# A change to a kernel

A Trainium2 kernel in Tile for eight cores. Each change is traced through the code before it is run; then its result is given, and at the end why.

## The inputs

From the reference program:

~~~python
kernel_name = 'mk_conv_preact_d4_conv_nchw8_8ea6ff'
~~~

The reference program's inputs, by name, type and shape, before any split over the cores:

~~~text
x: bfloat16 [8192, 8, 16, 16]
L0_conv_core0: bfloat16 [1, 8, 8, 8]
L0_conv_core1: bfloat16 [8, 16, 16, 8]
L0_conv_core2: bfloat16 [8, 16, 16, 1]
L0_conv_bias: bfloat16 [8, 16, 16]
L1_conv_lin_w: bfloat16 [8, 8, 9]
L1_conv_lin_b: bfloat16 [8, 8]
L1_conv_gamma: bfloat16 [8]
L1_conv_beta: bfloat16 [8]
L3_conv_lin_w: bfloat16 [8, 8, 9]
L3_conv_lin_b: bfloat16 [8, 8]
L3_conv_gamma: bfloat16 [8]
L3_conv_beta: bfloat16 [8]
~~~

## The kernel

This version passes the check below.

~~~python
import numpy as np
import ml_dtypes
import concourse.bass as bass
from concourse import mybir
from concourse.replica_groups import get_cc_xor_peer_info
BF = mybir.dt.bfloat16
F32 = mybir.dt.float32
A = mybir.AluOpType
AF = mybir.ActivationFunctionType
AX = mybir.AxisListType
P = 128
NT = 8
FEAT = 2048
NSB = 3
GN_EPS = 1e-5
BN_EPS = 1e-5
BN_N = 8192 * 256
GROUP = [list(range(8))]
def input_shard_spec():
    return {"x": (("core_a", "core_b", "hbm"), None, None, None)}
def _blur_matrix():
    co = np.arange(7, dtype=np.float64) - 3.0
    g = np.exp(-(co ** 2) / (2.0 * 1.5 ** 2))
    k2 = np.outer(g, g)
    k2 = (k2 / k2.sum()).astype(np.float32)
    m = np.zeros((16, 16, 16, 16), np.float32)
    for h in range(16):
        for w in range(16):
            for i in range(7):
                for j in range(7):
                    hh, ww = h + i - 3, w + j - 3
                    if 0 <= hh < 16 and 0 <= ww < 16:
                        m[hh, ww, h, w] = k2[i, j]
    return m.reshape(256, 256)
def kernel(tc, ins, outs):
    nc = tc.nc
    bf16 = ml_dtypes.bfloat16
    x = ins["x"].rearrange("(t p) c h w -> t p (c h w)", p=P)
    out = outs[0].rearrange("(r t p) c h w -> r t p (c h w)", r=8, p=P)
    gm = _blur_matrix()
    ident_np = np.eye(P, dtype=np.float32)
    pidx = np.arange(P)
    big = np.concatenate([gm[0:P, 0:176], gm[P:256, 80:256], -ident_np], axis=1).astype(bf16)
    mk2 = (pidx[:, None] % 16 == np.arange(16)[None]).astype(np.float32)
    mdh = [((pidx[:, None] % 16) - np.arange(16)[None] == d).astype(np.float32) for d in (-1, 0, 1)]
    msk = np.concatenate([mk2] + mdh, axis=1).astype(np.float32)
    idn_d = nc.inline_tensor(ident_np.astype(bf16), name="k_idn")
    big_d = nc.inline_tensor(big, name="k_big")
    rep_d = nc.inline_tensor((pidx[None] // 16 == np.arange(8)[:, None]).astype(bf16), name="k_rep")
    msk_d = nc.inline_tensor(msk, name="k_msk")
    PSUM = bass.MemoryType.PSUM
    ts = bass.ts
    with tc.tile_pool(name="const", bufs=1) as const, \
         tc.tile_pool(name="res", bufs=1) as res, \
         tc.tile_pool(name="small", bufs=4) as small:
        X = [res.tile([P, FEAT], BF, name=f"X{t}") for t in range(NT)]
        YA = res.tile([P, NT, FEAT], BF, name="YA")
        Y = [YA[:, t, :] for t in range(NT)]
        c1s = const.tile([P, P], BF, name="c1s")
        c2s = const.tile([8, 256], BF, name="c2s")
        c0s = const.tile([64, 8], BF, name="c0s")
        IDT = const.tile([P, P], BF, name="IDT")
        BIG = const.tile([P, 480], BF, name="BIG")
        MSK = const.tile([P, 64], F32, name="MSK")
        BI = const.tile([P, FEAT], BF, name="BI")
        nc.sync.dma_start(out=c1s[:], in_=ins["L0_conv_core1"].rearrange("a n m b -> (a n) (m b)"))
        nc.scalar.dma_start(out=IDT[:], in_=idn_d[:])
        nc.scalar.dma_start(out=c2s[:], in_=ins["L0_conv_core2"].rearrange("b n m o -> b (n m o)"))
        nc.scalar.dma_start(out=c0s[:], in_=ins["L0_conv_core0"].rearrange("o n m b -> (o n m) b"))
        nc.sync.dma_start(out=X[0][:], in_=x[0])
        nc.scalar.dma_start(out=MSK[:], in_=msk_d[:])
        for t in range(1, NT):
            nc.sync.dma_start(out=X[t][:], in_=x[t])
        nc.gpsimd.dma_start(out=BI[:], in_=ins["L0_conv_bias"].rearrange("c h w -> (c h w)").partition_broadcast(P))
        lw8 = const.tile([8, 2, 72], BF, name="lw8")
        REP = const.tile([8, P], BF, name="REP")
        gbb = const.tile([P, 4, 8], BF, name="gbb")
        nc.gpsimd.dma_start(out=lw8[:, 0, :], in_=ins["L1_conv_lin_w"].rearrange("i o k -> i (o k)"))
        nc.gpsimd.dma_start(out=REP[:], in_=rep_d[:])
        nc.gpsimd.dma_start(out=lw8[:, 1, :], in_=ins["L3_conv_lin_w"].rearrange("i o k -> i (o k)"))
        for i, nm_ in enumerate(("L1_conv_gamma", "L1_conv_beta", "L3_conv_gamma", "L3_conv_beta")):
            nc.gpsimd.dma_start(out=gbb[:, i, :], in_=ins[nm_][:].partition_broadcast(P))
        nc.gpsimd.dma_start(out=BIG[:], in_=big_d[:])
        GBF = const.tile([P, 4, 8], F32, name="GBF")
        nc.gpsimd.tensor_copy(GBF[:], gbb[:])
        GB = {ly: GBF[:, 2 * i:2 * i + 2, :].rearrange("p a c -> p (a c)") for i, ly in enumerate(("L1", "L3"))}
        L = {}
        IDN = IDT[:]
        NEGI = BIG[:, 352:480]
        BLUR = [(BIG[:, 0:176], 0), (BIG[:, 176:352], 80)]
        ones = const.tile([P, P], F32, name="ones")
        nc.vector.memset(ones[:], 1.0)
        mhalf = const.tile([P, 8], F32, name="mhalf")
        nc.vector.memset(mhalf[:], -0.5)
        onesb = const.tile([P, 1], BF, name="onesb")
        nc.vector.memset(onesb[:], 1.0)
        TW = {}
        def conv_weights(ly):
            TW[ly] = const.tile([P, 8, 16, 3], BF, name=f"TW{ly}")
            for dwo in range(3):
                acc = small.tile([P, 8, 16], F32, name="twacc", bufs=2)
                for dh in range(3):
                    lw = L[ly][:, :, dh * 3 + 2 - dwo].unsqueeze(2).to_broadcast([P, 8, 16])
                    mk = MSK[:, 16 + dh * 16:32 + dh * 16].unsqueeze(1).to_broadcast([P, 8, 16])
                    if dh == 0:
                        nc.gpsimd.tensor_tensor(acc[:], lw, mk, A.mult)
                    else:
                        tmp = small.tile([P, 8, 16], F32, name="twtmp", bufs=2)
                        nc.gpsimd.tensor_tensor(tmp[:], lw, mk, A.mult)
                        nc.gpsimd.tensor_tensor(acc[:] if dh < 2 else TW[ly][:, :, :, dwo], acc[:], tmp[:], A.add)
        def gn_scalars(src):
            st = small.tile([P, 4, 6], F32, name="gst")
            mv = small.tile([P, 4, 2], F32, name="gmv")
            for g in range(4):
                nc.vector.bn_stats(st[:, g, :], src[:, ts(g, 512)])
            for g in range(4):
                nc.vector.bn_aggr(mv[:, g, :], st[:, g, :])
            rs = small.tile([P, 4], F32, name="grs")
            nm = small.tile([P, 4], F32, name="gnm")
            nc.vector.tensor_scalar(rs[:], mv[:, :, 1], GN_EPS, None, A.add)
            nc.gpsimd.tensor_tensor(rs[:], rs[:], mhalf[:, 0:4], A.pow)
            nc.vector.tensor_scalar(nm[:], mv[:, :, 0], -1.0, None, A.mult)
            return rs, nm
        def normalize(dst, src, engs):
            rs, nm = gn_scalars(src)
            for g in range(4):
                engs[g].tensor_scalar(dst[:, ts(g, 512)], src[:, ts(g, 512)],
                                      nm[:, g:g + 1], rs[:, g:g + 1], A.add, A.mult)
        def transpose_strided(gT, g, pst):
            gv = g.rearrange("p (q w) -> p q w", w=16)
            for hf in range(2):
                tp = pst.tile([P, 8, P], BF, name="tp")
                for k in range(8):
                    nc.tensor.transpose(tp[:, k, :], gv[:, :, hf * 8 + k], IDN)
                nc.scalar.activation(gT[:, hf * 8:hf * 8 + 8, :], tp[:], AF.Copy)
        def conv(ps, gT, tw, b):
            acc = ps.tile([P, 512], F32, name="acc")
            av = acc[:].rearrange("p (q w) -> p q w", w=16)
            twv = tw[:].rearrange("p c h d -> p (c h) d")
            for w in range(16):
                lo, hi = max(w - 1, 0), min(w + 1, 15)
                nc.tensor.matmul(av[:, :, lo:hi + 1], lhsT=gT[:, w, :],
                                 rhs=twv[:, ts(b, 32), lo - w + 1:hi - w + 2],
                                 start=(w == 0), stop=(w == 15), skip_group_check=True)
            return acc
        def bn_affine(tot, ly, name):
            ab = const.tile([P, 16], F32, name=name)
            mean = const.tile([P, 16], F32, name=name + "m")
            var = const.tile([P, 8], F32, name=name + "v")
            nc.vector.tensor_scalar(mean[:], tot, 1.0 / BN_N, None, A.mult)
            nc.vector.tensor_tensor(var[:], mean[:, 0:8], mean[:, 0:8], A.mult)
            nc.vector.tensor_tensor(var[:], mean[:, 8:16], var[:], A.subtract)
            nc.vector.tensor_scalar(var[:], var[:], BN_EPS, None, A.add)
            nc.gpsimd.tensor_tensor(var[:], var[:], mhalf[:], A.pow)
            nc.vector.tensor_tensor(ab[:, 0:8], var[:], GB[ly][:, 0:8], A.mult)
            nc.vector.tensor_tensor(var[:], mean[:, 0:8], ab[:, 0:8], A.mult)
            nc.vector.tensor_tensor(ab[:, 8:16], GB[ly][:, 8:16], var[:], A.subtract)
            return ab
        def bn_exchange(cc, sem, part, name, gat, ps):
            loc = ps.tile([P, 512], F32, name="acc")
            nc.tensor.matmul(loc[0:1, 0:16], lhsT=ones[:, 0:1], rhs=part, start=True, stop=True)
            mine = const.tile([1, 16], F32, name=name + "mine")
            nc.vector.tensor_copy(mine[:], loc[0:1, 0:16])
            inc = cc.remote_dma_broadcast_einops(gat[:], mine[:], remote_sem=sem, repeat="R p f -> S p (R f)")
            cc.wait_inc(sem, inc, acquire=[gat[:]])
            tot = ps.tile([P, 512], F32, name="acc")
            nc.tensor.matmul(tot[:, 0:P], lhsT=ones[0:1, :], rhs=gat[:], start=True, stop=True)
            red = const.tile([P, 16], F32, name=name + "red")
            nc.vector.tensor_reduce(red[:], tot[:, 0:P].rearrange("p (r f) -> p f r", r=8), axis=AX.X, op=A.add)
            return red
        def evac(k, dst, src):
            if k % 2:
                nc.vector.tensor_copy(dst, src)
            else:
                nc.scalar.activation(dst, src, AF.Copy)
        bst = const.tile([P, NT, 4, 6], F32, name="bst")
        with tc.tile_pool(name="wp", bufs=1) as wp, \
             tc.tile_pool(name="rot", bufs=2) as rot, \
             tc.tile_pool(name="ps1", bufs=5, space=PSUM) as ps, \
             tc.tile_pool(name="pst1", bufs=3, space=PSUM) as pst:
            W = wp.tile([P, 16, FEAT], BF, name="W")
            Wv = W[:].rearrange("p (m0 f) n -> p m0 f n", f=2)
            c1T = const.tile([8, 16, P], BF, name="c1T")
            for hf in range(2):
                tp = pst.tile([P, 8, P], BF, name="tp")
                for k in range(8):
                    m = hf * 8 + k
                    nc.tensor.transpose(tp[0:8, k, :], c1s[:, m * 8:m * 8 + 8], IDN)
                evac(hf, c1T[:, hf * 8:hf * 8 + 8, :], tp[0:8])
            D = YA[:, 2:4, :].rearrange("p a (n m q) -> p (a n) m q", m=16, q=16)
            for i in range(8):
                acc = ps.tile([P, 512], F32, name="acc")
                for j in range(2):
                    nc.tensor.matmul(acc[:, ts(j, 256)], lhsT=c1T[:, 2 * i + j, :], rhs=c2s[:], start=True, stop=True)
                evac(i, D[:, :, 2 * i:2 * i + 2, :].rearrange("p n m q -> p m n q"),
                     acc[:].rearrange("p (m n q) -> p m n q", m=2, n=16))
            c0r = const.tile([64, 8, 16], BF, name="c0r")
            nc.vector.tensor_copy(c0r[:], c0s[:].unsqueeze(2).to_broadcast([64, 8, 16]))
            acc = ps.tile([P, 512], F32, name="acc")
            nc.tensor.matmul(acc[:, 0:64], lhsT=c0r[:].rearrange("p a b -> p (a b)"), rhs=IDN[0:64, 0:64], start=True, stop=True)
            C0B = const.tile([P, 8, 16, 8], BF, name="C0B")
            for n1 in range(16):
                nc.vector.tensor_scalar(C0B[:, :, n1, :], acc[:, 0:64].rearrange("p (n m) -> p m n", m=8),
                                        MSK[:, n1:n1 + 1], None, A.mult)
            C0f = C0B[:].rearrange("p a b c -> p (a b c)")
            def s0_norm(t):
                g = rot.tile([P, FEAT], BF, name="g")
                normalize(g, X[t], [nc.gpsimd] * 4)
                nc.gpsimd.tensor_tensor(X[t][:], X[t][:], BI[:], A.add)
                return g
            def s0_trans(g):
                gT = rot.tile([P, 16, P], BF, name="gT")
                for hf in range(2):
                    tp = pst.tile([P, 8, P], BF, name="tp")
                    for k in range(8):
                        nc.tensor.transpose(tp[:, k, :], g[:, ts(hf * 8 + k, P)], IDN)
                    nc.scalar.activation(gT[:, hf * 8:hf * 8 + 8, :], tp[:], AF.Copy)
                return gT
            def s0_mm(t, gT):
                xv = X[t][:].rearrange("p (n0 n1 n2) -> p n2 n1 n0", n0=8, n1=16)
                for q in range(4):
                    acc = ps.tile([P, 512], F32, name="acc")
                    for kt in range(16):
                        nc.tensor.matmul(acc[:], lhsT=gT[:, kt, :], rhs=W[:, kt, ts(q, 512)], start=(kt == 0), stop=(kt == 15))
                    dst = xv[:, q * 4:q * 4 + 4]
                    nc.vector.tensor_tensor(dst, acc[:].rearrange("p (n2 n1 n0) -> p n2 n1 n0", n1=16, n0=8), dst, A.add)
            def s1_norm(t):
                g1 = rot.tile([P, FEAT], BF, name="g1")
                normalize(g1, X[t], [nc.gpsimd, nc.vector, nc.gpsimd, nc.vector])
                return g1
            def s1_conv(t, g1):
                gT1 = rot.tile([P, 16, P], BF, name="gT1")
                transpose_strided(gT1, g1[:], pst)
                for b in range(4):
                    acc = conv(ps, gT1, TW["L1"], b)
                    nc.vector.bn_stats(bst[:, t, b, :], acc[:].rearrange("p (c f) -> p f c", c=2))
                    nc.scalar.activation(Y[t][:, ts(b, 512)], acc[:], AF.Copy)
            acc = ps.tile([P, 512], F32, name="acc")
            nc.tensor.matmul(acc[:, 0:144], lhsT=REP[:], rhs=lw8[:].rearrange("p a b -> p (a b)"), start=True, stop=True)
            LW = const.tile([P, 2, 8, 9], BF, name="LW")
            nc.vector.tensor_copy(LW[:].rearrange("p a o k -> p (a o k)"), acc[:, 0:144])
            L["L1"], L["L3"] = LW[:, 0], LW[:, 1]
            g = s0_norm(0)
            k = 0
            for n2 in range(16):
                for hf in range(2):
                    for mh in range(2):
                        acc = ps.tile([P, 512], F32, name="acc")
                        nc.tensor.matmul(acc[:], lhsT=D[:, n2, hf * 8:hf * 8 + 8, :].rearrange("p m q -> p (m q)"),
                                         rhs=C0f[:, ts(mh, 512)], start=True, stop=True)
                        evac(k, Wv[:, mh * 4:mh * 4 + 4, hf, ts(n2, P)], acc[:].rearrange("p (m n) -> p m n", m=4))
                        k += 1
            gT = s0_trans(g)
            conv_weights("L1")
            g1 = None
            for t in range(NT):
                s0_mm(t, gT)
                if t + 1 < NT:
                    g = s0_norm(t + 1)
                    gT = s0_trans(g)
                if t > 0:
                    s1_conv(t - 1, g1)
                g1 = s1_norm(t)
            conv_weights("L3")
            s1_conv(NT - 1, g1)
        bsv = bst[:].rearrange("p t b (c s) -> p t (b c) s", s=3)
        bmean, bm2 = bsv[:, :, :, 1], bsv[:, :, :, 2]
        part = const.tile([P, 16], F32, name="part1")
        sq = const.tile([P, NT, 8], F32, name="sq1")
        nc.vector.tensor_tensor(sq[:], bmean, bmean, A.mult)
        nc.vector.scalar_tensor_tensor(sq[:], sq[:], 256.0, bm2, A.mult, A.add)
        nc.vector.tensor_reduce(part[:, 8:16], sq[:].rearrange("p t c -> p c t"), axis=AX.X, op=A.add)
        nc.vector.tensor_reduce(part[:, 0:8], bmean.rearrange("p t c -> p c t"), axis=AX.X, op=A.add)
        nc.vector.tensor_scalar(part[:, 0:8], part[:, 0:8], 256.0, None, A.mult)
        gat1 = const.tile([1, P], F32, name="gat1")
        with tc.tile_pool(name="s2", bufs=2, reuse_waits="tile") as s2, \
             tc.tile_pool(name="psg", bufs=1, space=PSUM, reuse_waits="tile") as psg, \
             tc.tile_pool(name="pst2", bufs=2, space=PSUM, reuse_waits="tile") as pst, \
             tc.tile_pool(name="ps2", bufs=4, space=PSUM, reuse_waits="tile") as ps:
            with tc.collective(replica_groups=GROUP, shared_outs=[gat1[:]], sems=1) as cc:
                red = bn_exchange(cc, cc.sems[0], part[:], "b1", gat1, ps)
            ab1 = bn_affine(red[:], "L1", "ab1")
            CA = psg.tile([P, 512], F32, name="CA")
            CB = psg.tile([P, 512], F32, name="CB")
            def gn_tail(st, dst, src, eng):
                mv = small.tile([P, 4, 2], F32, name="gmv")
                for g in range(4):
                    nc.vector.bn_aggr(mv[:, g, :], st[:, g, :])
                rs = small.tile([P, 4], F32, name="grs")
                nm = small.tile([P, 4], F32, name="gnm")
                nc.vector.tensor_scalar(rs[:], mv[:, :, 1], GN_EPS, None, A.add)
                nc.gpsimd.tensor_tensor(rs[:], rs[:], mhalf[:, 0:4], A.pow)
                nc.vector.tensor_scalar(nm[:], mv[:, :, 0], -1.0, None, A.mult)
                for g in range(4):
                    eng.tensor_scalar(dst[:, ts(g, 512)], src[:, ts(g, 512)],
                                      nm[:, g:g + 1], rs[:, g:g + 1], A.add, A.mult)
            def prep(t, M):
                r = s2.tile([P, FEAT], BF, name="r")
                st = small.tile([P, 4, 6], F32, name="gst")
                for g in range(4):
                    for c in (2 * g, 2 * g + 1):
                        nc.scalar.activation(r[:, ts(c, 256)], Y[t][:, ts(c, 256)], AF.Relu,
                                             scale=ab1[:, c:c + 1], bias=ab1[:, 8 + c:9 + c])
                    nc.vector.tensor_tensor(X[t][:, ts(g, 512)], X[t][:, ts(g, 512)], r[:, ts(g, 512)], A.add)
                    nc.vector.bn_stats(st[:, g, :], X[t][:, ts(g, 512)])
                    if g < 3:
                        yield
                gn_tail(st, M, X[t], nc.vector)
                nc.vector.tensor_scalar(M[:], M[:], 0.0, 1.0, A.max, A.min)
                yield
            def iterate(t, M, Mn, it):
                if it:
                    st = small.tile([P, 4, 6], F32, name="gst")
                for hf in range(2):
                    tp = pst.tile([P, 8, P], BF, name="tp")
                    for k in range(8):
                        nc.tensor.transpose(tp[:, k, :], M[:, ts(hf * 8 + k, P)], IDN)
                    MT = s2.tile([P, 8, P], BF, name=f"MT{it}")
                    MS = s2.tile([P, 8, P], BF, name=f"MS{it}")
                    if it == 0:
                        nc.vector.tensor_copy(MT[:], tp[:])
                    else:
                        nc.scalar.activation(MT[:], tp[:], AF.Copy)
                    nc.scalar.activation(MS[:], tp[:], AF.Square)
                    for pr in range(2):
                        qq = hf * 2 + pr
                        cols = ts(qq, 512)
                        f = ps.tile([P, 512], F32, name="acc")
                        l = ps.tile([P, 512], F32, name="acc")
                        for dst, src in ((f, MT), (l, MS)):
                            for k in range(4):
                                rhs, o = BLUR[k % 2]
                                o += (k // 2) * 256
                                nc.tensor.matmul(dst[:, o:o + 176], lhsT=src[:, pr * 4 + k, :], rhs=rhs,
                                                 start=(k == 0), stop=False, skip_group_check=True)
                        f2 = s2.tile([P, 512], BF, name="f2", bufs=4)
                        nc.scalar.activation(f2[:], f[:], AF.Square)
                        nc.tensor.matmul(l[:], lhsT=NEGI, rhs=f2[:], start=False, stop=True, skip_group_check=True)
                        nc.tensor.matmul(f[:], lhsT=NEGI, rhs=M[:, cols], start=False, stop=True, skip_group_check=True)
                        e = s2.tile([P, 512], BF, name="e", bufs=4)
                        nc.scalar.activation(e[:], l[:], AF.Exp, scale=-10.0)
                        t_ = s2.tile([P, 512], BF, name="t", bufs=4)
                        nc.vector.scalar_tensor_tensor(t_[:], e[:], 1.0, f[:], A.min, A.mult)
                        nc.gpsimd.tensor_tensor(Mn[:, cols], M[:, cols], t_[:], A.add)
                        if it:
                            nc.vector.tensor_scalar(Mn[:, cols], Mn[:, cols], 0.5, None, A.is_gt)
                            nc.vector.tensor_tensor(X[t][:, cols], X[t][:, cols], Mn[:, cols], A.add)
                            nc.vector.bn_stats(st[:, qq, :], X[t][:, cols])
                        if qq < 3:
                            yield
                if it:
                    gn_tail(st, Y[t], X[t], nc.gpsimd)
                yield
            def gram(t):
                first, last = t == 0, t == NT - 1
                gv = Y[t].rearrange("p (q w) -> p w q", w=16)
                for w in range(16):
                    lhs = gv[:, w, :]
                    if 0 < w < 15:
                        nw = min(3, 16 - w)
                        nc.tensor.matmul(CA[:, 0:nw * P], lhsT=lhs, rhs=gv[:, w:w + nw, :],
                                         start=False, stop=False, skip_group_check=True)
                    elif w == 0:
                        nc.tensor.matmul(CA[:, 384:512], lhsT=lhs, rhs=gv[:, 0, :],
                                         start=first, stop=False, skip_group_check=True)
                        nc.tensor.matmul(CA[:, P:384], lhsT=lhs, rhs=gv[:, 1:3, :],
                                         start=False, stop=last, skip_group_check=True)
                        nc.tensor.matmul(CB[:, P + 1:P + 2], lhsT=lhs, rhs=onesb[:],
                                         start=first, stop=False, skip_group_check=True)
                    else:
                        nc.tensor.matmul(CB[:, 0:P], lhsT=lhs, rhs=gv[:, 15, :],
                                         start=False, stop=False, skip_group_check=True)
                    if w:
                        col = P + (2 if w == 15 else 0)
                        nc.tensor.matmul(CB[:, col:col + 1], lhsT=lhs, rhs=onesb[:],
                                         start=False, stop=last and w == 15, skip_group_check=True)
                    if w % 4 == 3:
                        yield
            TF = const.tile([P, 3, P], F32, name="TF")
            TS = const.tile([P, 3, 8], F32, name="TS")
            nc.gpsimd.tensor_copy(TF[:], TW["L3"][:].rearrange("p c h d -> p d (c h)"))
            nc.vector.tensor_reduce(TS[:], TF[:].rearrange("p d (c h) -> p d c h", h=16), axis=AX.X, op=A.add)
            def newM():
                return s2.tile([P, FEAT], BF, name="M", bufs=3)
            M0 = {}
            M1 = {}
            for t in (0, 1):
                M0[t] = newM()
                for _ in prep(t, M0[t]):
                    pass
            for t in range(NT + 2):
                gens = []
                if t < NT:
                    M1[t] = s2.tile([P, FEAT], BF, name="M1")
                    gens.append(iterate(t, M0[t], M1[t], 0))
                if 0 < t <= NT:
                    U2 = s2.tile([P, FEAT], BF, name="U2")
                    gens.append(iterate(t - 1, M1[t - 1], U2, 1))
                if t + 2 < NT:
                    M0[t + 2] = newM()
                    gens.append(prep(t + 2, M0[t + 2]))
                if t >= 2:
                    gens.append(gram(t - 2))
                for step in range(4):
                    for g_ in gens:
                        next(g_)
            MO = const.tile([P, 5, P], F32, name="MO")
            E = const.tile([P, 2, P], F32, name="E")
            SV = const.tile([P, 3], F32, name="SV")
            nc.vector.tensor_copy(E[:, 0, :], CA[:, 384:512])
            nc.vector.tensor_copy(E[:, 1, :], CB[:, 0:P])
            nc.vector.tensor_copy(SV[:], CB[:, P:P + 3])
            nc.scalar.activation(MO[:, 1:3, :].rearrange("p a b -> p (a b)"), CA[:, P:384], AF.Copy, scale=2.0)
            nc.vector.tensor_tensor(MO[:, 3, :], CA[:, 0:P], E[:, 0, :], A.add)
            nc.vector.tensor_tensor(MO[:, 4, :], CA[:, 0:P], E[:, 1, :], A.add)
            nc.vector.tensor_tensor(MO[:, 0, :], MO[:, 3, :], E[:, 1, :], A.add)
            SD = const.tile([P, 3], F32, name="SD")
            nc.vector.tensor_tensor(SD[:, 2:3], SV[:, 0:1], SV[:, 1:2], A.add)
            nc.vector.tensor_tensor(SD[:, 0:1], SV[:, 0:1], SV[:, 2:3], A.add)
            nc.vector.tensor_tensor(SD[:, 1:2], SD[:, 2:3], SV[:, 2:3], A.add)
            U = ps.tile([P, 512], F32, name="acc")
            uo = [(1, 0, 1), (1, 1, 2), (2, 3, 2), (0, 4, 0), (0, 1, 1), (0, 2, 2)]
            for i, (o, mi, ti) in enumerate(uo):
                nc.tensor.matmul(U[:, ts(o, P)], lhsT=MO[:, mi, :], rhs=TF[:, ti, :], start=(i == 0), stop=(i == 5),
                                 skip_group_check=True)
            QT = const.tile([P, 3, P], F32, name="QT")
            nc.vector.tensor_tensor(QT[:].rearrange("p a b -> p (a b)"), U[:, 0:384], TF[:].rearrange("p a b -> p (a b)"), A.mult)
            part3 = const.tile([P, 16], F32, name="part3")
            nc.vector.tensor_reduce(part3[:, 8:16], QT[:].rearrange("p d (c h) -> p c d h", h=16), axis=AX.XY, op=A.add)
            nc.vector.tensor_scalar(part3[:, 0:8], TS[:, 0, :], SD[:, 0:1], None, A.mult)
            for dd in (1, 2):
                nc.vector.scalar_tensor_tensor(part3[:, 0:8], TS[:, dd, :], SD[:, dd:dd + 1], part3[:, 0:8], A.mult, A.add)
        with tc.tile_pool(name="rv", bufs=1, reuse_waits="tile") as rv, \
             tc.tile_pool(name="rot3", bufs=2, reuse_waits="tile") as rot, \
             tc.tile_pool(name="pst3", bufs=3, space=PSUM, reuse_waits="tile") as pst, \
             tc.tile_pool(name="ps3", bufs=5, space=PSUM, reuse_waits="tile") as ps:
            R = [rv.tile([P, 7, FEAT], BF, name=f"R{i}") for i in range(NSB)]
            gat3 = const.tile([1, P], F32, name="gat3")
            shared = [gat3[:]] + [r_[:] for r_ in R]
            with tc.collective(replica_groups=GROUP, shared_outs=shared, sems=1 + NT + NT - NSB) as cc:
                red3 = bn_exchange(cc, cc.sems[NT], part3[:], "b3", gat3, ps)
                ab3 = bn_affine(red3[:], "L3", "ab3")
                for t in range(NT):
                    gT3 = rot.tile([P, 16, P], BF, name="gT")
                    transpose_strided(gT3, Y[t], pst)
                    r = rot.tile([P, FEAT], BF, name="r")
                    for b in range(4):
                        acc = conv(ps, gT3, TW["L3"], b)
                        for c2 in range(2):
                            c = 2 * b + c2
                            nc.scalar.activation(r[:, ts(c, 256)], acc[:, ts(c2, 256)], AF.Relu,
                                                 scale=ab3[:, c:c + 1], bias=ab3[:, 8 + c:9 + c])
                    nc.vector.tensor_tensor(X[t][:], X[t][:], r[:], A.add)
                for arm in tc.SwitchCoreId([mybir.EngineType.Pool, mybir.EngineType.SP], n=128):
                    rank = arm.logical % 8
                    if rank == 0:
                        cc.wait_entry_barrier(synchronizes=shared)
                        peers = {r_: get_cc_xor_peer_info(arm.logical ^ r_, r_) for r_ in range(1, 8)}
                        back = {r_: get_cc_xor_peer_info(arm.logical, r_) for r_ in range(1, 8)}
                        for j in range(NT):
                            tot = sum(bin(p.peer_dma_mask).count("1") for p in peers.values())
                            cc.wait_inc(cc.sems[j], tot, acquire=[R[j % NSB][:]])
                            nc.sync.dma_start(out=out[0, j], in_=X[j][:])
                            for r_ in range(1, 8):
                                nc.sync.dma_start(out=out[r_, j], in_=R[j % NSB][:, r_ - 1, :])
                            if j + NSB < NT:
                                for r_ in range(1, 8):
                                    p = back[r_]
                                    cc.remote_sem_update(cc.sems[NT + 1 + j], pid=p.peer_pid, routing_id=p.peer_routing_id,
                                                         dma_engine_mask=p.peer_dma_mask, release=[R[j % NSB][:, r_ - 1, :]])
                    else:
                        p = get_cc_xor_peer_info(arm.logical, rank)
                        b_ = get_cc_xor_peer_info(arm.logical ^ rank, rank)
                        for j in range(NT):
                            if j >= NSB:
                                cc.wait_inc(cc.sems[NT + 1 + j - NSB], bin(b_.peer_dma_mask).count("1"),
                                            acquire_for_writing=[R[j % NSB][:, rank - 1, :]], block_collective=True)
                            cc.remote_dma(R[j % NSB][:, rank - 1, :], X[j][:], remote_sem=cc.sems[j], pid=p.peer_pid,
                                          routing_id=p.peer_routing_id, dma_engine_mask=p.peer_dma_mask)
~~~

## The check

Each version is built for the chip and then run in the instruction-level simulator with its race detector on. The run must end, and the outputs must be finite and agree with the reference within bounds. A version can fail by a data race, a semaphore race, a deadlock, NaN or inf, wrong values, a read of memory that it has not written, or a refusal by the build. The simulator fills memory that was never written with NaN and refuses most reads of bytes that still belong to an earlier tile. Tile gives a tile its slot at its first write; tiles of one tag take their slots in the order in which the code first writes them, while other ready work may be reordered; a deadlock over slots is found when the kernel is built. The race detector takes semaphore waits and drains, with what follows from them, as order. Queue order serves between TensorE's matmuls and transposes, except in the row-tile case below; on another engine it does not order a compute instruction's write after an earlier compute instruction's read, whatever the distance. It also counts as data races, when nothing orders them, two engines on one PSUM bank and 32-partition quadrant, reads included; two matmuls from different row tiles of one tiling mode into one bank and quadrant; and two Pool instructions in which different Q7 cores both read or both write the same 16 partitions, the cores being counted from each operand's start partition. A wait on an engine's compute instruction covers its earlier compute instructions. Most reads of SBUF or PSUM bytes last written under another tensor's name are refused, padding included.

## Change 1, to the kernel above

~~~diff
--- before.py
+++ after.py
@@ -437,43 +437,48 @@
             R = [rv.tile([P, 7, FEAT], BF, name=f"R{i}") for i in range(NSB)]
             gat3 = const.tile([1, P], F32, name="gat3")
             shared = [gat3[:]] + [r_[:] for r_ in R]
-            with tc.collective(replica_groups=GROUP, shared_outs=shared, sems=1 + NT + NT - NSB) as cc:
-                red3 = bn_exchange(cc, cc.sems[NT], part3[:], "b3", gat3, ps)
+            pieces = [(0, q, slice(q * 512, q * 512 + 512)) for q in range(4)] + [(j, 3 + j, slice(0, FEAT)) for j in range(1, NT)]
+            NP_ = len(pieces)
+            def conv3(t):
+                gT3 = rot.tile([P, 16, P], BF, name="gT")
+                transpose_strided(gT3, Y[t], pst)
+                return [conv(ps, gT3, TW["L3"], b) for b in range(4)]
+            with tc.collective(replica_groups=GROUP, shared_outs=shared, sems=NP_ + 1 + NT - NSB) as cc:
+                accs = conv3(0)
+                red3 = bn_exchange(cc, cc.sems[NP_], part3[:], "b3", gat3, ps)
                 ab3 = bn_affine(red3[:], "L3", "ab3")
                 for t in range(NT):
-                    gT3 = rot.tile([P, 16, P], BF, name="gT")
-                    transpose_strided(gT3, Y[t], pst)
+                    if t:
+                        accs = conv3(t)
                     r = rot.tile([P, FEAT], BF, name="r")
                     for b in range(4):
-                        acc = conv(ps, gT3, TW["L3"], b)
                         for c2 in range(2):
                             c = 2 * b + c2
-                            nc.scalar.activation(r[:, ts(c, 256)], acc[:, ts(c2, 256)], AF.Relu,
+                            nc.scalar.activation(r[:, ts(c, 256)], accs[b][:, ts(c2, 256)], AF.Relu,
                                                  scale=ab3[:, c:c + 1], bias=ab3[:, 8 + c:9 + c])
-                    nc.vector.tensor_tensor(X[t][:], X[t][:], r[:], A.add)
+                        if t == 0:
+                            nc.vector.tensor_tensor(X[t][:, ts(b, 512)], X[t][:, ts(b, 512)], r[:, ts(b, 512)], A.add)
+                    if t:
+                        nc.vector.tensor_tensor(X[t][:], X[t][:], r[:], A.add)
+                ov = out.rearrange("r t p f -> t p r f")
                 for arm in tc.SwitchCoreId([mybir.EngineType.Pool, mybir.EngineType.SP], n=128):
                     rank = arm.logical % 8
                     if rank == 0:
                         cc.wait_entry_barrier(synchronizes=shared)
-                        peers = {r_: get_cc_xor_peer_info(arm.logical ^ r_, r_) for r_ in range(1, 8)}
-                        back = {r_: get_cc_xor_peer_info(arm.logical, r_) for r_ in range(1, 8)}
-                        for j in range(NT):
-                            tot = sum(bin(p.peer_dma_mask).count("1") for p in peers.values())
-                            cc.wait_inc(cc.sems[j], tot, acquire=[R[j % NSB][:]])
-                            nc.sync.dma_start(out=out[0, j], in_=X[j][:])
-                            for r_ in range(1, 8):
-                                nc.sync.dma_start(out=out[r_, j], in_=R[j % NSB][:, r_ - 1, :])
-                            if j + NSB < NT:
-                                for r_ in range(1, 8):
-                                    p = back[r_]
-                                    cc.remote_sem_update(cc.sems[NT + 1 + j], pid=p.peer_pid, routing_id=p.peer_routing_id,
-                                                         dma_engine_mask=p.peer_dma_mask, release=[R[j % NSB][:, r_ - 1, :]])
+                        tot = sum(bin(get_cc_xor_peer_info(arm.logical ^ r_, r_).peer_dma_mask).count("1") for r_ in range(1, 8))
+                        for j, s_, cols in pieces:
+                            cc.wait_inc(cc.sems[s_], tot, acquire=[R[j % NSB][:, :, cols]])
+                            nc.sync.dma_start(out=out[0, j][:, cols], in_=X[j][:, cols])
+                            nc.sync.dma_start(out=ov[j][:, 1:8, cols], in_=R[j % NSB][:, :, cols])
+                            if cols.stop == FEAT and j + NSB < NT:
+                                cc.remote_sem_update_broadcast(cc.sems[NP_ + 1 + j], release=[R[j % NSB][:]])
+                        for j in range(NT - NSB):
+                            cc.wait_inc(cc.sems[NP_ + 1 + j], 2, block_collective=True)
                     else:
                         p = get_cc_xor_peer_info(arm.logical, rank)
-                        b_ = get_cc_xor_peer_info(arm.logical ^ rank, rank)
-                        for j in range(NT):
+                        for j, s_, cols in pieces:
+                            dst = R[j % NSB][:, rank - 1, cols]
                             if j >= NSB:
-                                cc.wait_inc(cc.sems[NT + 1 + j - NSB], bin(b_.peer_dma_mask).count("1"),
-                                            acquire_for_writing=[R[j % NSB][:, rank - 1, :]], block_collective=True)
-                            cc.remote_dma(R[j % NSB][:, rank - 1, :], X[j][:], remote_sem=cc.sems[j], pid=p.peer_pid,
+                                cc.wait_inc(cc.sems[NP_ + 1 + j - NSB], 2, acquire_for_writing=[dst], block_collective=True)
+                            cc.remote_dma(dst, X[j][:, cols], remote_sem=cc.sems[s_], pid=p.peer_pid,
                                           routing_id=p.peer_routing_id, dma_engine_mask=p.peer_dma_mask)
~~~

### Trace

1. Inventory, in diff order.
- `pieces`, `NP_`: tile 0 becomes four 512-column pieces, tiles 1 to 7 stay whole; semaphore indices move.
- `conv3(t)`: holds the transposes and the four convs; tags "gT", "tp", "acc".
- `sems=NP_ + 1 + NT - NSB`: new total; the exchange uses `cc.sems[NP_]`.
- `accs = conv3(0)` goes ahead of `bn_exchange`: four "acc" banks live across the exchange.
- Loop: Relu reads `accs[b]`; for t=0 the X add is split by 512 columns.
- `ov`: a DRAM view of the output; seven stores become one.
- Rank 0: waits per piece; `remote_sem_update_broadcast` replaces seven `remote_sem_update`; five trailing waits are added.
- Other ranks: send per piece; the credit wait is now 2.

2. Pieces and semaphores. The list is (0,0,0:512), (0,1,512:1024), (0,2,1024:1536), (0,3,1536:2048), then (1,4) through (7,10). So `NP_` = 11. The total is 11+1+8-3 = 17, indices 0 to 16. The exchange takes 11. Credits are `NP_ + 1 + j` for j = 0..4, which is 12..16. A sender at j=3 waits on `NP_+1+0` = 12, and at j=7 on 16. Rank 0 signals under `j + NSB < NT`, so j = 0..4, also 12..16. No index is shared between two meanings.

3. PSUM count in the third phase. `pst3` has 3 buffers of [P,8,P] BF, 2048 bytes each, one bank. `ps3` has 5 buffers of one bank. All 8 banks are in use, as before. `conv3(0)` now takes four of the five "acc" slots, and their readers are the Relus whose `scale` and `bias` are `ab3`. `ab3` comes from `red3`, and that from `tot`. Can `loc` and `tot` both find slots?

4. Run in first-write order: acc0, acc1, acc2, acc3, `loc`, `tot`. `loc` takes the fifth slot. Its only reader is `nc.vector.tensor_copy(mine[:], loc[0:1, 0:16])`, which needs nothing from acc0 to acc3. After that copy, `loc` is released. `tot` is the sixth tile. Under a strict ring it would want acc0's slot, whose release waits for the Relu, which waits for `tot`: a cycle. Tile's scheduler, however, allocates a slot from the free pool, and at that moment the fifth slot is the one that is free. `tot` is written there, reduced into `red`, and released. So four accumulators plus one reused bank suffice; with five buffers there is no slack but no cycle.

5. The trips after that. At t=1, `conv3(1)` asks for four more. `tot`'s slot is free, and the others come free as the t=0 Relus read `accs[0]`, `accs[1]`, and so on. Those Relus need only `ab3` and `r`. The same holds at t=4 and t=7. "r" has two buffers: tile t's `r` is released by the X add, which does not depend on later tiles. "gT" with two buffers is released when its 64 matmuls (four convs of 16) finish, and those need only `acc` slots. No loop of waits appears.

6. TensorE order. The conv matmuls of tile 0 now precede the `loc` matmul on that queue. They need `Y[0]`, written in the last-but-one stage by `gn_tail`, and `TW["L3"]`, written in the first phase. None needs a result of the exchange, so a blocked `tot` matmul is not in front of anything it needs. Each acc has its own bank; the vector read of `loc` or `tot` is in another bank from the ScalarE reads of `accs`, and Tile covers same-bank pairs.

7. The split X add. For t=0 and b=0..3, `X[0][:, ts(b,512)]` adds `r[:, ts(b,512)]`, just written by the two Relus with c = 2b and 2b+1, covering columns 512b to 512b+511. For t≥1 the whole add follows all eight Relus. The four column blocks together cover 2048. The values match those of the former single add.

8. Reception at rank 0. For piece (0,1) the sender with rank 3 writes `R[0][:, 2, 512:1024]` and increments `sems[1]`; rank 0 waits for `tot`, the sum of bits of seven `peer_dma_mask` values, as before per transfer. Does a 512-column transfer still raise it by the number of mask bits? Its mask is still `p.peer_dma_mask`, only the row is shorter, and a separate semaphore serves each piece. The full sum thus stands for all seven arrivals of that piece. The acquire names `R[0][:, :, cols]`, exactly the bytes read next. The name `tot` here is a Python integer in `kernel`'s scope and does not touch the helper's tile.

9. The merged store. `ov[j][:, 1:8, cols]` has shape [128, 7, 512] for a piece of tile 0 and [128, 7, 2048] for the others; the partition dim leads, r steps over a whole eighth of the output, f is contiguous. The source `R[j % NSB][:, :, cols]` has the same shape, with later dims inside the partition's row, which is the legal form. ov index r receives slice r-1, and the sender with rank r wrote `rank - 1`. Row placement agrees. The local store `out[0, j][:, cols]` reads X columns completed by Tile's dependency.

10. Slot reuse. R[0] carries j=0, 3, 6. The credit for j=0 is sent only at `cols.stop == FEAT`, i.e. piece 3, with `release=[R[0][:]]`. That names the whole tile, so the four stores of pieces 0 to 3 are all earlier readers that must finish. Piece (3,6) at a sender waits `sems[12]` before writing `dst`. The last pair is j=4 to j=7, slot 1, semaphore 16. The order is store, release, credit, write.

11. The credit count. The old wait was the bits of the mask; the new constant is 2, at every core. Is 2 the increment of `remote_sem_update_broadcast`? Its body is not printed, and the Trainium skill does not say. If the increment per core differed, every sender would hang at j=3. The printed lines hold no contrary figure. Rank 0 also waits for 2 on each of 12..16, which fits a broadcast that includes the caller, as the gather of eight through `remote_dma_broadcast_einops` includes its own row. Each semaphore gets one broadcast and one wait per core, so different increments cannot meet the same wait.

12. Trailing waits. Rank 0's five waits come after its last store. The broadcasts they await were issued earlier in the same arm at j=0..4, before them and needing none of them. They cannot close a cycle if the caller is a target.

13. Weighing. No slot cycle, unordered overwrite or index error is left in the printed lines. The riskiest access is the `tot` write with four accumulators held; it closes at `nc.vector.tensor_copy(mine[:], loc[0:1, 0:16])`, which frees the fifth slot. The remaining doubt is the unseen broadcast increment of 2, whose failure would be a hang. The forecast is that the version passes.

Verdict before the run: it passes the check (chance of passing: 75 in 100).

### Result

The version passed the check.

## Why change 1 passed

A near version failed with a semaphore race:

~~~text
concourse.bass_interp.WorkerRaceCondition: Worker process crashed during simulation: 1 (exit code 1)
Worker 1 raised bass_rust.SemaphoreRace: SP (I-17269) waits for semaphore $101 collective_0_88 >= 18, which can be met by core 0 (I-5748) (incremented it to 18) and also by Pool (I-12581) (incremented it to 20): on hardware the wait may pass after either.
~~~

From that version to this one:

~~~diff
--- before.py
+++ after.py
@@ -473,4 +473,6 @@
                             if cols.stop == FEAT and j + NSB < NT:
                                 cc.remote_sem_update_broadcast(cc.sems[NP_ + 1 + j], release=[R[j % NSB][:]])
+                        for j in range(NT - NSB):
+                            cc.wait_inc(cc.sems[NP_ + 1 + j], 2, block_collective=True)
                     else:
                         p = get_cc_xor_peer_info(arm.logical, rank)
~~~

Rank 0 calls `cc.remote_sem_update_broadcast(cc.sems[NP_ + 1 + j], ...)`. The call adds 2 to that credit slot on every core, rank 0 included. The other arms announce that 2 through `cc.wait_inc(cc.sems[NP_ + 1 + j - NSB], 2, ...)`. Rank 0 is where the design could most easily have broken: it gains the same count and needs none of it. The passing version keeps this right with `for j in range(NT - NSB): cc.wait_inc(cc.sems[NP_ + 1 + j], 2, block_collective=True)`. Every arm then announces 2 on the five slots 12 to 16.

The near version lacks only those two lines, so rank 0 announces 0. Arms may announce different totals on one slot; the join then pads the lower ones up to the largest, here 2. The message fits: an SP wait for `>= 18` can be met by core 0's increment to 18 and by a Pool increment to 20. The Pool step from 18 to 20 adds 2, the amount by which the join pads rank 0's arm, and the two added lines take that padding away. The broadcast's own 2 and the padded 2 are unordered, so either can satisfy the wait. Which slot `$101` is, and what its count was before it reached 18, the message does not say.

The four held accumulators are also safe: copying `loc` into `mine` frees the fifth bank for `tot`.

On a chip. No chip run of this version is shown, and a pass in the simulator leaves that open.

The trace in hindsight. Step 11 came nearest: "Each semaphore gets one broadcast and one wait per core" states the balance that the near version breaks, but it rested on a guessed increment and missed the join's padding. Step 13 therefore named `tot` as the riskiest access instead of rank 0's unmatched credit. A false statement, step 11: "If the increment per core differed, every sender would hang at j=3". A wait for 2 hangs only if the increment is below 2; a larger one satisfies it. Step 13 repeats the error where it says that a wrong increment "would be a hang". The 2 agrees with what a push adds at each receiver, and the pass rules out a smaller increment. The pass settles the slot question that step 3 asks and step 4 answers and the caller-as-target doubt of step 12. The indices 12 to 16 and the total of 17 recount correctly.

To carry over. When a signal sent from one arm becomes a broadcast that also reaches its sender, check that each arm, the sender's included, announces the same count on that semaphore, since the join pads an arm that announces less, and that padding races with a wait when it is ordered neither after the wait nor after the increments that the wait counted.
